# Four-layer graph network: hypergraph, GCN, attention diffusion and mean aggregation

A Trainium2 kernel in raw Bass, and a series of changes to it. Each change is traced through the code, then its result is given.

The kernel takes the rows of `x` in tiles of 128 partitions, four slots to a group, and runs four layers (`hyper`, `gcn`, `diffuse`, `mean`) over all groups, with `x_res` stored to `out` after each layer. Most fp32 matmul operands are split into a high part, mostly copied by ScalarE, and a low part, computed by VectorE or Pool; for most of these TensorE sums three products into the two PSUM banks of a slot. TensorE, ScalarE, VectorE and Pool all walk the same step list, `ORDERS[layer]` or `LAST[layer]`, and each performs its own part of a step; a name ending in `_n` works on the next group. Named semaphores order the engines: `i` or `nl(layer, g, t)` is the count that slot `t` of group `g` reaches, and a wait for that count minus `SLOTS` guards the reuse of a buffer. SP loads `x_in` and the adjacency ahead and stores `x_res` when `s["final"]` is raised.

## The inputs

The reference program's inputs, by name, type and shape:

~~~text
x: float32 [128, 64, 512]
adj: float32 [128, 64, 64]
L0_gnn_W1: float32 [1024, 512]
L0_gnn_b1: float32 [1024]
L0_gnn_gamma: float32 [1024]
L0_gnn_beta: float32 [1024]
L0_gnn_W2: float32 [512, 1024]
L0_gnn_b2: float32 [512]
L1_gnn_W1: float32 [512, 512]
L1_gnn_b1: float32 [512]
L1_gnn_W2: float32 [512, 512]
L1_gnn_b2: float32 [512]
L1_gnn_W3: float32 [512, 512]
L1_gnn_b3: float32 [512]
L2_gnn_Wv: float32 [512, 512]
L2_gnn_bv: float32 [512]
L2_gnn_aw: float32 [1024, 1]
L2_gnn_ab: float32 [1]
L2_gnn_Wk: float32 [3, 512, 512]
L2_gnn_bk: float32 [3, 512]
L3_gnn_W: float32 [512, 1024]
~~~

## The kernel

This version passes the check below. Parts that the changes do not touch are left out, as marked.

~~~python
from contextlib import ExitStack
import numpy as np
import concourse.bass as bass
from concourse import mybir
P = 128
SLOTS = 4
F32 = mybir.dt.float32
F32R = mybir.dt.float32r
ALU = mybir.AluOpType
ACT = mybir.ActivationFunctionType
AX_X = mybir.AxisListType.X
EPS_LN = 1e-5
EPS_ALPHA = 1e-12
EPS_DEG = 1e-6
LEAK = 0.2
def order_hyper():
    return [
        ("lin1", 0), ("adj0", 3), ("lin1", 1), ("mid", 0), ("resid", 0), ("lin1", 2), ("mid", 1), ("resid", 1),
        ("lin1", 3), ("mid", 2), ("resid", 2), ("mid", 3), ("resid", 3),
        ("adja", 0), ("adja", 1), ("lina", 0), ("adjb", 0), ("stats_n", 0), ("hprep_n", 0), ("lina", 1), ("adjb", 1),
        ("hprep_n", 1), ("norm_n", 0), ("hprep_n", 2), ("split_n", 0), ("hprep_n", 3), ("linb", 0), ("hyp_n", 0),
        ("adja", 2), ("stats_n", 1), ("norm_n", 1), ("split_n", 1), ("linb", 1), ("hyp_n", 1),
        ("adja", 3), ("lina", 2), ("adjb", 2), ("stats_n", 2), ("norm_n", 2), ("split_n", 2),
        ("lina", 3), ("adjb", 3), ("stats_n", 3), ("linb", 2), ("hyp_n", 2), ("norm_n", 3), ("split_n", 3),
        ("adj0_n", 0), ("linb", 3), ("hyp_n", 3), ("adj0_n", 1), ("adj0_n", 2),
    ]
def order_gcn():
    steps = []
    for c in range(3):
        for t in range(SLOTS):
            if c == 2 and t < 3:
                steps += [("asplit_n", t), ("split_n", t)]
            steps.append((f"lin{c}", t))
            if t == 0:
                steps.append((f"adj{c}", 3))
            else:
                steps.append((f"adj{c + 1}", t - 1) if c < 2 else ("adj0_n", t - 1))
            if c == 0:
                steps.append(("resid", t))
            if c == 1:
                steps += [("stats_n", t)] + ([("norm_n", t - 1)] if t else [])
            if c == 2 and t == 0:
                steps.append(("norm_n", 3))
            if c == 2 and t == 3:
                steps += [("asplit_n", 3), ("split_n", 3)]
    return steps
def order_diffuse():
    return [
        ("lin2", 0), ("tr", 3), ("sj", 0), ("lin2", 1), ("sj", 1), ("tt", 0), ("lin2", 2), ("sj", 2), ("tt", 1),
        ("lin2", 3), ("sj", 3), ("tt", 2), ("lin1", 0), ("resid", 0), ("tt", 3), ("adj1", 0), ("lin1", 1),
        ("adj1", 1), ("resid", 1), ("lin1", 2), ("adj1", 2), ("stats_n", 0), ("resid", 2),
        ("lin1", 3), ("adj1", 3), ("norm_n", 0), ("stats_n", 1), ("resid", 3),
        ("lin0", 0), ("adj0", 0), ("norm_n", 1), ("stats_n", 2), ("lin0", 1), ("adj0", 1), ("tr_n", 0),
        ("norm_n", 2), ("stats_n", 3), ("lin0", 2), ("adj0", 2), ("tr_n", 1), ("norm_n", 3),
        ("lin0", 3), ("adj0", 3), ("tr_n", 2),
    ]
def order_mean():
    return [
        ("wb", 0), ("tr", 3), ("asplit", 0), ("wb", 1), ("asplit", 1), ("resid", 0), ("wb", 2), ("asplit", 2),
        ("resid", 1), ("wb", 3), ("asplit", 3), ("resid", 2), ("resid", 3),
        ("wa", 0), ("stats_n", 0), ("ag", 0), ("norm_n", 0), ("wa", 1), ("stats_n", 1), ("ag", 1), ("norm_n", 1),
        ("tr_n", 0), ("wa", 2), ("stats_n", 2), ("ag", 2), ("norm_n", 2), ("tr_n", 1), ("wa", 3), ("stats_n", 3),
        ("ag", 3), ("norm_n", 3), ("tr_n", 2),
    ]
ORDERS = [order_hyper(), order_gcn(), order_diffuse(), order_mean()]
RENAMED = [{"hprep_n": None, "hyp_n": None}, {"asplit_n": None, "split_n": None, "adj0_n": "tr_n"}, {},
           {"stats_n": None, "norm_n": None, "tr_n": None}]
LAST = [[(ren.get(name, name), t) for name, t in order if ren.get(name, name)] for order, ren in zip(ORDERS, RENAMED)]
LAST[0] = [step for name, t in LAST[0] for step in ([("asplit_n", t)] if name == "split_n" else []) + [(name, t)]]
SPLIT_AFTER = [
# ... lines 71 to 76 left out
PLACE = [[0, 1, 2, 3], [4, 5, 0], [3, 2, 1], [4, 5]]
RAW = 4
def graph_stack(nc, x, adj, adj_t, w0a, w0b, gamma_c, b0a, beta_c, b0b, w1, b1, wv_t, bv_c, aw_c, ab, wk, bk, w3_t, out):
    rows, F = x.shape
    N = adj.shape[1]
    HID = w0a.shape[1]
    TILES = rows // P
    GROUPS = TILES // SLOTS
    KB = F // P
    assert 2 * N == P and HID == 2 * F and F == 512 and TILES % SLOTS == 0
    with ExitStack() as ctx:
        def sb(name, shape, dt=F32):
            return ctx.enter_context(nc.sbuf_tensor(name, shape, dt))
        def sem(name):
            return ctx.enter_context(nc.semaphore(name))
        def sems(prefix, names):
            return {k: sem(prefix + k) for k in names.split()}
# ... lines 94 to 116 left out
        bk_bc = sb("bk_bc", [P, F])
        ident = sb("ident", [P, P])
        ones = sb("ones", [P, P])
        block_ones = sb("block_ones", [P, P])
        spread = sb("spread", [P, 2, P])
        cols = sb("cols", [P, 29])
        gamma_col, beta_col = cols[:, 0:8], cols[:, 8:16]
        bv_col, aw_col, ab_col = cols[:, 16:20], cols[:, 20:28], cols[:, 28:29]
        consts = sb("consts", [P, 4])
        eps_ln = sb("eps_ln", [P, 1])
        half_neg, c_bias, cj_tmp = consts[:, 0:1], consts[:, 1:2], consts[:, 2:3]
        stats = sb("stats", [P, SLOTS, 12])
        moments = sb("moments", [P, SLOTS, 2])
        var_eps = sb("var_eps", [P, SLOTS])
        rstd = sb("rstd", [P, SLOTS])
        stats2 = sb("stats2", [P, SLOTS, 12])
        moments2 = sb("moments2", [P, SLOTS, 2])
        var_eps2 = sb("var_eps2", [P, SLOTS])
        rstd2 = sb("rstd2", [P, SLOTS])
        size = sb("size", [P, 4, SLOTS])
# ... lines 137 to 140 left out
        D_SUM, D_POS, D_ZERO, D_SAFE, D_INV, D_OUT, M_SUM, DM_SUM = range(8)
        score = sb("score", [P, 6, SLOTS])
        S_J, S_I, S_IB, S_SUM, S_EPS, S_INV = range(6)
        ps = ctx.enter_context(nc.psum_tensor("ps", [P, SLOTS, 2, F], F32))
        def edge(t):
            return wide[:, t, F:F + P]
        def diag(t):
            return wide[:, t, F + P:F + 2 * P]
        def f32(ap):
            return ap.bitcast(F32)
# ... lines 151 to 162 left out
        s2 = sems("l2_", "s_j s_i s_ib diag tr tr_hi tr_lo lin2 row2_hi row2_lo sj score leak exp alpha s_eps s_inv trans "
                         "tt tt_hi tt_lo adj1 row1_hi row1_lo adj0 biased")
        s3 = sems("l3_", "asplit_hi asplit_lo deg deg_max deg_inv tr tr_hi tr_lo wb row_hi row_lo wa ag scaled summed")
        def n(g, t):
            return g * SLOTS + t + 1
        def nl(layer, g, t):
            return g * SLOTS + (layer * TILES + t + 1)
        def target(layer, g, name):
            if not name.endswith("_n"):
                return layer, g
            return (layer + 1, 0) if isinstance(g, int) and g + 1 == GROUPS else (layer, g + 1)
        def first(g):
            return isinstance(g, int) and g == 0
        FULL = GROUPS - 1
        scores_blocks = [wv_t[k * P:(k + 1) * P, :] for k in range(KB)]
        layer_blocks = [
            [(PLACE[0][u], k, w0a[k * P:(k + 1) * P, u * F:(u + 1) * F]) for u in range(2) for k in range(KB)]
            + [(PLACE[0][2 + u], k, w0b[(u * KB + k) * P:(u * KB + k + 1) * P, :]) for u in range(2) for k in range(KB)],
            [(PLACE[1][c], k, w1[c][k * P:(k + 1) * P, :]) for c in range(3) for k in range(KB)],
            [(PLACE[2][c], k, wk[c, k * P:(k + 1) * P, :]) for c in (2, 1, 0) for k in range(KB)],
            [(PLACE[3][u], k, w3_t[(u * KB + k) * P:(u * KB + k + 1) * P, :]) for u in (1, 0) for k in range(KB)],
        ]
        split_blocks = [b for blocks in layer_blocks for b in blocks]
        block_end = [sum(len(b) for b in layer_blocks[:layer + 1]) for layer in range(4)]
        BETA0 = 2 * KB
        def start_block(eng, q):
            if q < KB:
                src = scores_blocks[q]
            else:
                src = split_blocks[q - KB][2]
                if q - RAW >= KB:
                    eng.wait_ge(s["raw_lo"], q - RAW - KB + 1)
                elif q >= RAW:
                    eng.wait_ge(s["spread_used"], 2 * (q - RAW) + 2)
            eng.dma_start(raw[:, q % RAW, :], src).then_inc(raw_loaded[q % RAW], 16)
        def wait_block(eng, q):
            eng.wait_ge(raw_loaded[q % RAW], 16 * (q // RAW + 1))
        block = ctx.enter_context(nc.Block())
        def groups(eng, layer, body):
            body(layer, 0, ORDERS[layer])
            with eng.Fori(1, GROUPS - 1) as g:
                body(layer, g, ORDERS[layer])
            body(layer, GROUPS - 1, LAST[layer])
# ... lines 206 to 210 left out
        def _(sp):
            def load_x(layer, g, t):
                if layer > 0 or not first(g):
                    sp.wait_ge(s["resid"], nl(layer, g, t) - SLOTS)
                if layer > 0:
                    sp.wait_ge(x_stored[t], 16 * ((layer - 1) * GROUPS + 1) + 16 * g)
                src = (x_tiles if layer == 0 else out_tiles)[bass.ds(g * SLOTS + t, 1)]
                sp.dma_start(x_in[:, t, :], src.rearrange("n p f -> p (n f)")).then_inc(x_loaded[t], 16)
            def load_adj(layer, g):
                before = layer - 1 if first(g) else layer
# ... lines 221 to 236 left out
            def store_x(layer, g, t):
                sp.wait_ge(s["final"], nl(layer, g, t))
                sp.dma_start(out_tiles[bass.ds(g * SLOTS + t, 1)].rearrange("n p f -> p (n f)"), x_res[:, t, :]
                             ).then_inc(x_stored[t], 16)
            sp.wait_ge(s["ready"], 1)
            load_adj(0, 0)
            for t in range(SLOTS):
                load_x(0, 0, t)
            for a, b, v in ((0, 8, gamma_c), (8, 16, beta_c), (16, 20, bv_c), (20, 28, aw_c)):
                sp.dma_start(cols[:, a:b], v).then_inc(s["cols_loaded"], 16)
            sp.dma_start(ab_col, ab.to_broadcast([P, 1])).then_inc(s["cols_loaded"], 16)
            for q in range(KB + BETA0):
                start_block(sp, q)
            for c in range(3):
                sp.dma_start(x_res[:, c, :], bk[c:c + 1, :].to_broadcast([P, F])).then_inc(s["bk_loaded"], 16)
            for u in range(2):
                sp.dma_start(b0a_bc[:, u, :], b0a[:, u * F:(u + 1) * F].to_broadcast([P, F])).then_inc(s["vec_loaded"], 16)
            sp.dma_start(b0b_bc[:], b0b.to_broadcast([P, F])).then_inc(s["vec_loaded"], 16)
            sp.dma_start(b1_bc[:], b1[2].to_broadcast([P, F])).then_inc(s["vec_loaded"], 16)
            for q in range(KB + BETA0, KB + block_end[0]):
                start_block(sp, q)
            def body(layer, g, order):
                nxt = target(layer, g, "_n")
                if nxt[0] < 4 and nxt[0] < 2:
                    load_adj(*nxt)
                if nxt[0] < 4:
                    for t in range(SLOTS):
                        load_x(*nxt, t)
                if nxt[0] in (2, 3):
                    load_adj(*nxt)
                for t in range(SLOTS):
                    store_x(layer, g, t)
# ... lines 269 to 273 left out
        def _(pe):
            def product(out_ap, lhs_hi, lhs_lo, rhs_hi, rhs_lo, start=True, stop=True):
                nc.tensor.matmul(out_ap, lhs_hi, rhs_hi, start=start, stop=False)
                nc.tensor.matmul(out_ap, lhs_hi, rhs_lo, start=False, stop=False)
                return nc.tensor.matmul(out_ap, lhs_lo, rhs_hi, start=False, stop=stop)
            def linear(bank, t, place, start=True, stop=True):
                for k in range(KB):
                    last = product(ps[:, t, bank, :], col_hi[:, t, k * P:(k + 1) * P], col_lo[:, t, k * P:(k + 1) * P],
                                   w_hi[:, place, k, :], w_lo[:, place, k, :],
                                   start=start and k == 0, stop=stop and k == KB - 1)
                return last
            def mix_transposed(t):
                for k in range(KB):
                    last = product(ps[:, t, 0, k * P:(k + 1) * P],
                                   row_hi[:, t, k * P:(k + 1) * P], row_lo[:, t, k * P:(k + 1) * P],
                                   adj_hi[:, t, :], adj_lo[:, t, :])
                return last
            def mix(bank, t, start=True):
                return product(ps[:, t, bank, :], adj_hi[:, t, :], adj_lo[:, t, :], row_hi[:, t, :], row_lo[:, t, :],
                               start=start)
            def transposes(t):
                for k in range(KB):
                    last = nc.tensor.transpose(ps[:, t, 0, k * P:(k + 1) * P], normed[:, t, k * P:(k + 1) * P], ident[:])
                return last
            def hyper(g, name, t, i):
# ... lines 299 to 306 left out
                if name == "adj0":
                    pe.wait_ge(s0["d_sum"], i)
                    pe.wait_ge(s["split_lo"], nl(0, g, t))
                    mix_transposed(t).then_inc(s0["adj0"], 1)
                if name == "lin1":
                    pe.wait_ge(s0["adj0_lo"], i)
# ... lines 313 to 316 left out
                    linear(0, t, PLACE[0][0])
                    linear(1, t, PLACE[0][1]).then_inc(s0["lin1"], 1)
                if name == "adja":
                    pe.wait_ge(s0["rowa_lo"], i)
                    mix_transposed(t).then_inc(s0["adja"], 1)
                if name == "lina":
                    pe.wait_ge(s0["adja_lo"], i)
                    linear(1, t, PLACE[0][2], stop=False)
                if name == "adjb":
                    pe.wait_ge(s0["rowb_lo"], i)
                    mix_transposed(t).then_inc(s0["adjb"], 1)
                if name == "linb":
                    pe.wait_ge(s0["adjb_lo"], i)
                    linear(1, t, PLACE[0][3], start=False).then_inc(s0["linb"], 1)
            def gcn(g, name, t, i):
                c = int(name[3])
                if name == "adj0":
                    pe.wait_ge(s["split_lo"], nl(1, g, t))
                    pe.wait_ge(s1["asplit_lo"], i)
                    if first(g):
                        pe.wait_ge(s0["adjb_lo"], n(FULL, t))
                elif name in ("adj1", "adj2"):
                    pe.wait_ge(s1[f"row{c - 1}_lo"], i)
# ... lines 340 to 348 left out
            def diffuse(g, name, t, i):
                if name == "tr":
                    pe.wait_ge(s["norm"], nl(2, g, t))
                    if first(g):
                        pe.wait_ge(s1["adj2_lo"], n(FULL, t))
                    transposes(t).then_inc(s2["tr"], 1)
                if name == "lin2":
# ... lines 356 to 375 left out
                if name == "adj0":
                    pe.wait_ge(s2["row1_lo"], i)
                    mix(1, t, start=False).then_inc(s2["adj0"], 1)
            def mean(g, name, t, i):
                if name == "tr":
                    pe.wait_ge(s["norm"], nl(3, g, t))
                    if not first(g):
                        pe.wait_ge(s3["summed"], i - SLOTS)
                    transposes(t).then_inc(s3["tr"], 1)
                if name == "wb":
                    pe.wait_ge(s3["tr_lo"], i)
                    pe.wait_ge(s["final"], nl(3, g, t) - SLOTS)
                    if first(g):
                        pe.wait_ge(s["raw_lo"], block_end[3])
                    linear(1, t, PLACE[3][1]).then_inc(s3["wb"], 1)
                if name == "wa":
                    linear(0, t, PLACE[3][0])
                if name == "ag":
                    pe.wait_ge(s3["row_lo"], i)
                    pe.wait_ge(s3["asplit_lo"], i)
                    mix(1, t).then_inc(s3["ag"], 1)
            WORK = [(hyper, ("hyp", "adj0", "lin1", "adja", "lina", "adjb", "linb")),
# ... lines 398 to 400 left out
            def body(layer, g, order):
                for name, t in order:
                    L, G = target(layer, g, name)
                    work, names = WORK[L]
                    if name.removesuffix("_n") in names:
                        work(G, name.removesuffix("_n"), t, n(G, t))
# ... lines 407 to 429 left out
        def _(act):
            def relu(out_ap, in_ap):
                return nc.scalar.activation(out_ap, in_ap, ACT.Relu)
            def copy(out_ap, in_ap):
                return nc.scalar.activation(out_ap, in_ap, ACT.Copy)
            def split_weights(b):
                place, k, _ = split_blocks[b]
                if BETA0 <= b < block_end[0]:
                    act.wait_ge(s["raw_scaled"], b - BETA0 + 1)
                else:
                    wait_block(act, KB + b)
                copy(w_hi[:, place, k, :], raw[:, (KB + b) % RAW, :]).then_inc(s["raw_hi"], 1)
            def split(layer, g, t):
                act.wait_ge(s["norm"], nl(layer, g, t))
                relu(normed[:, t, :], normed[:, t, :]).then_inc(s["relu"], 1)
                act.wait_ge(s["relu"], nl(layer, g, t))
                if layer == 0 and not first(g):
                    act.wait_ge(s0["adjb"], n(g, t) - SLOTS)
                elif layer == 1 and first(g):
                    act.wait_ge(s0["adjb"], n(FULL, t))
                elif layer == 1:
                    act.wait_ge(s1["adj2"], n(g, t) - SLOTS)
                copy(row_hi[:, t, :], normed[:, t, :]).then_inc(s["split_hi"], 1)
            def hyper(g, name, t, i):
                if name == "split":
                    split(0, g, t)
                if name == "hyp":
                    act.wait_ge(s0["hyp"], i)
                    if not first(g):
                        act.wait_ge(s0["dm_sum"], g)
                    nc.scalar.activation(adj_hi[:, t, :], ps[:, t, 0, 0:P], ACT.Copy,
                                         accum_out=deg[:, M_SUM, t:t + 1]).then_inc(s0["m_hi"], 1)
                if name in ("adj0", "adja", "adjb"):
                    act.wait_ge(s0[name], i)
                    copy(col_hi[:, t, :], ps[:, t, 0, :]).then_inc(s0[name + "_hi"], 1)
                if name == "lin1":
                    act.wait_ge(s0["affine"], i)
                    relu(wide[:, t, :], wide[:, t, :]).then_inc(s0["relu2"], 1)
                if name == "mid":
                    act.wait_ge(s0["norm2"], i)
                    copy(row_hi[:, t, :], wide[:, t, 0:F]).then_inc(s0["rowa_hi"], 1)
                if name == "adja":
                    copy(row_hi[:, t, :], wide[:, t, F:HID]).then_inc(s0["rowb_hi"], 1)
            def gcn(g, name, t, i):
                if name == "split":
                    split(1, g, t)
                if name == "asplit":
                    act.wait_ge(s["adj_loaded"], 32 * (GROUPS + 1) + 32 * g)
                    if first(g):
                        act.wait_ge(s0["adjb"], n(FULL, t))
                    else:
                        act.wait_ge(s1["adj2"], i - SLOTS)
# ... lines 482 to 505 left out
            def mean(g, name, t, i):
                if name == "tr":
                    act.wait_ge(s3["tr"], i)
                    relu(col_hi[:, t, :], ps[:, t, 0, :]).then_inc(s3["tr_hi"], 1)
                if name == "wb":
                    act.wait_ge(s3["wb"], i)
                    copy(row_hi[:, t, :], ps[:, t, 1, :]).then_inc(s3["row_hi"], 1)
                if name == "asplit":
                    act.wait_ge(s["adj_loaded"], 32 * (3 * GROUPS + 1) + 32 * g)
                    if first(g):
                        act.wait_ge(s2["adj0"], n(FULL, t))
                    else:
                        act.wait_ge(s3["ag"], i - SLOTS)
                    copy(adj_hi[:, t, :], adj_in[:, t, :]).then_inc(s3["asplit_hi"], 1)
            WORK = [hyper, gcn, diffuse, mean]
            def body(layer, g, order):
                last = isinstance(g, int) and g == GROUPS - 1 and layer < 3
                b = block_end[layer]
                if last:
                    if layer == 1:
                        act.wait_ge(s0["linb"], TILES)
                    if layer == 2:
                        act.wait_ge(s1["lin1"], TILES)
                    start_block(act, KB + b)
                for name, t in order:
                    L, G = target(layer, g, name)
                    WORK[L](G, name.removesuffix("_n"), t, n(G, t))
                    if last and layer == 0 and (name, t) == ("mid", 3):
                        for c in range(2):
                            act.dma_start(b0a_bc[:, c, :], b1[c].to_broadcast([P, F])).then_inc(s["b1_loaded"], 16)
                    if last and (name, t) in SPLIT_AFTER[layer]:
                        if b + 1 < block_end[layer + 1]:
# ... lines 538 to 543 left out
            for t in range(SLOTS - 1):
                hyper(0, "adj0", t, n(0, t))
            for b in range(block_end[0]):
                split_weights(b)
            for layer in range(4):
                groups(act, layer, body)
        @block.vector
        def _(dve):
            V = nc.vector
            def lo_of(out_ap, full, hi):
                return V.tensor_tensor(out_ap, full, f32(hi), ALU.subtract)
            def carry_wait():
                V.memset(consts[:, 3:4], 0.0)
            def statistics(layer, g, t):
                dve.wait_ge(x_loaded[t], 16 * (layer * GROUPS + 1) + 16 * g)
                V.bn_stats(stats[:, t, 0:6], x_in[:, t, :]).then_inc(s["stats"], 1)
                dve.wait_ge(s["stats"], nl(layer, g, t))
                carry_wait()
                V.bn_aggr(moments[:, t, :], stats[:, t, 0:6]).then_inc(s["moments"], 1)
            def normalise(layer, g, t):
                dve.wait_ge(s["rstd"], nl(layer, g, t))
                i = n(g, t)
                if layer == 0 and not first(g):
                    dve.wait_ge(s0["res_b"], i - SLOTS)
                if layer == 1 and first(g):
                    dve.wait_ge(s0["res_b"], n(FULL, t))
                if layer == 1 and not first(g) or layer == 2 and first(g):
                    dve.wait_ge(s["split_lo"], nl(layer, g, t) - SLOTS)
                if layer == 2 and not first(g):
                    dve.wait_ge(s2["tr"], i - SLOTS)
                if layer == 3:
                    dve.wait_ge(s2["tr"] if first(g) else s3["tr"], n(FULL, t) if first(g) else i - SLOTS)
                V.tensor_scalar(normed[:, t, :], x_in[:, t, :], moments[:, t, 0:1], rstd[:, t:t + 1],
                                ALU.subtract, ALU.mult).then_inc(s["norm"], 1)
            def hyper(g, name, t, i):
                if name == "stats":
# ... lines 580 to 589 left out
                if name == "hprep" and t == SLOTS - 1:
                    V.tensor_tensor(w_sum[:], adj_in[:, :, 0], adj_in[:, :, N], ALU.add).then_inc(s0["w_sum"], 1)
                    dve.wait_ge(s0["inc"], i)
                    V.tensor_scalar_max(size[:, 1, :], size[:, 0, :], 1.0).then_inc(s0["size_max"], 1)
# ... lines 594 to 612 left out
                if name == "hyp" and t == SLOTS - 1:
# ... lines 614 to 619 left out
                    V.scalar_tensor_tensor(deg[:, D_SAFE, :], deg[:, D_SUM, :], 0.0, deg[:, D_ZERO, :],
                                           ALU.max, ALU.add).then_inc(s0["d_safe"], 1)
                    dve.wait_ge(s0["d_safe"], g + 1)
                    V.reciprocal(deg[:, D_INV, :], deg[:, D_SAFE, :]).then_inc(s0["d_inv"], 1)
# ... lines 624 to 629 left out
                if name in ("adj0", "adja", "adjb"):
                    dve.wait_ge(s0[name + "_hi"], i)
                    lo_of(col_lo[:, t, :], ps[:, t, 0, :], col_hi[:, t, :]).then_inc(s0[name + "_lo"], 1)
                if name == "lin1":
                    dve.wait_ge(s0["lin1"], i)
                    if first(g):
                        dve.wait_ge(s["vec_loaded"], 64)
                    else:
                        dve.wait_ge(s0["rowb_lo"], i - SLOTS)
                    V.scalar_tensor_tensor(wide[:, t, :], ps[:, t, :, :].rearrange("p a f -> p (a f)"),
                                           deg[:, D_OUT, t:t + 1], b0a_bc[:].rearrange("p a f -> p (a f)"),
                                           ALU.mult, ALU.add).then_inc(s0["affine"], 1)
                if name == "mid":
                    dve.wait_ge(s0["relu2"], i)
                    for h in range(2):
                        V.bn_stats(stats2[:, t, 6 * h:6 * h + 6], wide[:, t, h * F:(h + 1) * F]).then_inc(s0["stats2"], 1)
                    dve.wait_ge(s0["stats2"], 2 * i)
                    carry_wait()
                    V.bn_aggr(moments2[:, t, :], stats2[:, t, :]).then_inc(s0["moments2"], 1)
                    dve.wait_ge(s0["rstd2"], i)
                    V.tensor_scalar(wide[:, t, :], wide[:, t, :], moments2[:, t, 0:1], rstd2[:, t:t + 1],
                                    ALU.subtract, ALU.mult).then_inc(s0["norm2"], 1)
                if name == "resid":
                    dve.wait_ge(s0["res_b"], i)
                    V.scalar_tensor_tensor(x_res[:, t, :], beta_bc[:], deg[:, DM_SUM, t:t + 1], x_res[:, t, :],
                                           ALU.mult, ALU.add).then_inc(s0["res_beta"], 1)
                if name == "linb":
                    dve.wait_ge(s0["linb"], i)
                    dve.wait_ge(s0["res_beta"], i)
                    V.scalar_tensor_tensor(x_res[:, t, :], ps[:, t, 1, :], deg[:, D_OUT, t:t + 1], x_res[:, t, :],
                                           ALU.mult, ALU.add).then_inc(s["final"], 1)
            def gcn(g, name, t, i):
                if name == "stats":
# ... lines 663 to 668 left out
                if name in ("lin0", "lin1"):
                    c = int(name[3])
                    dve.wait_ge(s1[name], i)
                    if c == 0 and first(g):
                        dve.wait_ge(s["b1_loaded"], 32)
                        dve.wait_ge(s0["rowb_lo"], n(FULL, t))
                    V.tensor_tensor(wide[:, t, 0:F], ps[:, t, 1, :], b0a_bc[:, c, :], ALU.add).then_inc(s1[f"bias{c}"], 1)
                    dve.wait_ge(s1[f"row{c}_hi"], i)
                    V.scalar_tensor_tensor(row_lo[:, t, :], wide[:, t, 0:F], 0.0, f32(row_hi[:, t, :]),
                                           ALU.max, ALU.subtract).then_inc(s1[f"row{c}_lo"], 1)
                if name == "lin2":
                    dve.wait_ge(s1[name], i)
                    dve.wait_ge(s["resid"], nl(1, g, t))
                    V.tensor_tensor(x_res[:, t, :], ps[:, t, 1, :], x_res[:, t, :], ALU.add).then_inc(s["final"], 1)
            def diffuse(g, name, t, i):
                if name == "stats":
# ... lines 685 to 704 left out
                if name == "sj":
# ... lines 706 to 709 left out
                    V.scalar_tensor_tensor(edge(t), ps[:, t, 0, 0:P], score[:, S_IB, t:t + 1], block_ones[:],
                                           ALU.add, ALU.mult).then_inc(s2["score"], 1)
                    dve.wait_ge(s2["score"], i)
                    V.scalar_tensor_tensor(edge(t), edge(t), LEAK, edge(t), ALU.mult, ALU.max).then_inc(s2["leak"], 1)
                    dve.wait_ge(s2["exp"], i)
                    if t == 0:
# ... lines 716 to 723 left out
                    dve.wait_ge(s2["s_inv"], i)
                    V.tensor_scalar(edge(t), edge(t), score[:, S_INV, t:t + 1], None, ALU.mult).then_inc(s2["trans"], 1)
                if name == "tt":
                    dve.wait_ge(s2["tt_hi"], i)
# ... lines 728 to 731 left out
                if name == "adj0":
                    dve.wait_ge(s2["adj0"], i)
                    V.tensor_tensor(wide[:, t, 0:F], ps[:, t, 1, :], bk_bc[:], ALU.add).then_inc(s2["biased"], 1)
                    dve.wait_ge(s2["biased"], i)
                    dve.wait_ge(s["resid"], nl(2, g, t))
                    V.scalar_tensor_tensor(x_res[:, t, :], wide[:, t, 0:F], 0.0, x_res[:, t, :], ALU.max, ALU.add
                                           ).then_inc(s["final"], 1)
            def mean(g, name, t, i):
                if name == "stats":
                    statistics(3, g, t)
                if name == "norm":
                    normalise(3, g, t)
                if name == "tr":
                    dve.wait_ge(s3["tr_hi"], i)
                    V.scalar_tensor_tensor(col_lo[:, t, :], ps[:, t, 0, :], 0.0, f32(col_hi[:, t, :]),
                                           ALU.max, ALU.subtract).then_inc(s3["tr_lo"], 1)
                if name == "wb":
                    dve.wait_ge(s3["row_hi"], i)
                    lo_of(row_lo[:, t, :], ps[:, t, 1, :], row_hi[:, t, :]).then_inc(s3["row_lo"], 1)
                if name == "asplit":
                    if t == 0:
                        dve.wait_ge(s["rows_loaded"], 32 * (g + 1))
                    V.reduce_sum(deg[:, D_SUM, t:t + 1], edge(t), AX_X).then_inc(s3["deg"], 1)
                if name == "asplit" and t == SLOTS - 1:
                    dve.wait_ge(s3["deg"], i)
                    V.tensor_scalar_max(deg[:, D_SAFE, :], deg[:, D_SUM, :], EPS_DEG).then_inc(s3["deg_max"], 1)
                    dve.wait_ge(s3["deg_max"], g + 1)
                    V.reciprocal(deg[:, D_OUT, :], deg[:, D_SAFE, :]).then_inc(s3["deg_inv"], 1)
                if name == "ag":
                    dve.wait_ge(s3["ag"], i)
                    dve.wait_ge(s3["deg_inv"], g + 1)
                    V.tensor_scalar(wide[:, t, 0:F], ps[:, t, 1, :], deg[:, D_OUT, t:t + 1], None, ALU.mult
                                    ).then_inc(s3["scaled"], 1)
                    dve.wait_ge(s3["scaled"], i)
                    V.tensor_tensor(wide[:, t, 0:F], ps[:, t, 0, :], wide[:, t, 0:F], ALU.add).then_inc(s3["summed"], 1)
                    dve.wait_ge(s3["summed"], i)
                    dve.wait_ge(s["resid"], nl(3, g, t))
                    V.scalar_tensor_tensor(x_res[:, t, :], wide[:, t, 0:F], 0.0, x_res[:, t, :], ALU.max, ALU.add
                                           ).then_inc(s["final"], 1)
            WORK = [hyper, gcn, diffuse, mean]
            def body(layer, g, order):
                for name, t in order:
                    L, G = target(layer, g, name)
                    WORK[L](G, name.removesuffix("_n"), t, n(G, t))
            dve.wait_ge(s["ready"], 1)
            dve.wait_ge(s["cols_loaded"], 16 * 5)
            for b in range(KB):
# ... lines 779 to 790 left out
            V.tensor_copy(vi_bc[:], ps[:, 1, 1, :])
            V.tensor_tensor(cj_tmp, ps[:, 2, 1, 0:1], ab_col, ALU.add).then_inc(s["vec_const"], 1)
            dve.wait_ge(s["vec_const"], 1)
            V.tensor_tensor(c_bias, ps[:, 3, 1, 0:1], cj_tmp, ALU.add).then_inc(s["vec_out"], 1)
            for t in range(SLOTS):
                hyper(0, "hyp", t, n(0, t))
            for t in range(SLOTS - 1):
                hyper(0, "adj0", t, n(0, t))
            for j in range(2):
                V.tensor_scalar(spread[:, j, :], ones[:], beta_col[:, j:j + 1], None, ALU.mult).then_inc(s["spread"], 1)
            for j in range(2 * KB):
                q = KB + BETA0 + j
# ... lines 803 to 812 left out
        def _(pool):
            Q = nc.gpsimd
            def lo_of(out_ap, full, hi):
                return Q.tensor_tensor(out_ap, full, f32(hi), ALU.subtract)
            def split_weights(b):
                place, k, _ = split_blocks[b]
                pool.wait_ge(s["raw_hi"], b + 1)
                lo_of(w_lo[:, place, k, :], raw[:, (KB + b) % RAW, :], w_hi[:, place, k, :]).then_inc(s["raw_lo"], 1)
            def reciprocal_deviation(layer, g, t):
                pool.wait_ge(s["moments"], nl(layer, g, t))
                if layer > 0 or not first(g):
                    pool.wait_ge(s["norm"], nl(layer, g, t) - SLOTS)
                Q.tensor_tensor(var_eps[:, t:t + 1], moments[:, t, 1:2], eps_ln[:], ALU.add
                                ).then_inc(s["var_eps"], 1)
                pool.wait_ge(s["var_eps"], nl(layer, g, t))
                Q.tensor_tensor(rstd[:, t:t + 1], var_eps[:, t:t + 1], half_neg, ALU.pow).then_inc(s["rstd"], 1)
            def split(layer, g, t):
                pool.wait_ge(s["split_hi"], nl(layer, g, t))
                lo_of(row_lo[:, t, :], normed[:, t, :], row_hi[:, t, :]).then_inc(s["split_lo"], 1)
            def stored(layer, g, t):
                if layer > 0 or not first(g):
                    pool.wait_ge(x_stored[t], 16 * layer * GROUPS + 16 * g)
            def hyper(g, name, t, i):
                if name == "stats":
                    reciprocal_deviation(0, g, t)
                if name == "split":
                    split(0, g, t)
                if name == "mid":
                    pool.wait_ge(s0["moments2"], i)
                    Q.tensor_tensor(var_eps2[:, t:t + 1], moments2[:, t, 1:2], eps_ln[:], ALU.add
                                    ).then_inc(s0["var_eps2"], 1)
                    pool.wait_ge(s0["var_eps2"], i)
                    Q.tensor_tensor(rstd2[:, t:t + 1], var_eps2[:, t:t + 1], half_neg, ALU.pow).then_inc(s0["rstd2"], 1)
                    pool.wait_ge(s0["rowa_hi"], i)
                    lo_of(row_lo[:, t, :], wide[:, t, 0:F], row_hi[:, t, :]).then_inc(s0["rowa_lo"], 1)
                if name == "resid":
                    stored(0, g, t)
                    if first(g) and t == 0:
                        pool.wait_ge(s["vec_loaded"], 64)
                    pool.wait_ge(s["relu"], i)
                    Q.tensor_tensor(x_res[:, t, :], x_in[:, t, :], normed[:, t, :], ALU.add).then_inc(s["resid"], 1)
                    pool.wait_ge(s["resid"], i)
                    Q.tensor_tensor(x_res[:, t, :], x_res[:, t, :], b0b_bc[:], ALU.add).then_inc(s0["res_b"], 1)
                if name == "adja":
                    pool.wait_ge(s0["rowb_hi"], i)
                    lo_of(row_lo[:, t, :], wide[:, t, F:HID], row_hi[:, t, :]).then_inc(s0["rowb_lo"], 1)
            def gcn(g, name, t, i):
                if name == "stats":
                    reciprocal_deviation(1, g, t)
                if name == "split":
                    split(1, g, t)
                if name == "asplit":
                    pool.wait_ge(s1["asplit_hi"], i)
                    lo_of(adj_lo[:, t, :], adj_in[:, t, :], adj_hi[:, t, :]).then_inc(s1["asplit_lo"], 1)
                if name == "resid":
                    stored(1, g, t)
                    pool.wait_ge(s["norm"], nl(1, g, t))
                    Q.tensor_tensor(x_res[:, t, :], x_in[:, t, :], b1_bc[:], ALU.add).then_inc(s["resid"], 1)
            def diffuse(g, name, t, i):
                if name == "stats":
                    reciprocal_deviation(2, g, t)
                if name == "resid":
                    stored(2, g, t)
                    pool.wait_ge(s["norm"], nl(2, g, t))
                    Q.tensor_tensor(x_res[:, t, :], x_in[:, t, :], ones[:, 0:1].to_broadcast([P, F]), ALU.mult).then_inc(s["resid"], 1)
            def mean(g, name, t, i):
                if name == "stats":
                    reciprocal_deviation(3, g, t)
                if name == "resid":
                    stored(3, g, t)
                    pool.wait_ge(s["norm"], nl(3, g, t))
                    Q.tensor_tensor(x_res[:, t, :], x_in[:, t, :], ones[:, 0:1].to_broadcast([P, F]), ALU.mult).then_inc(s["resid"], 1)
                if name == "asplit":
                    pool.wait_ge(s3["asplit_hi"], i)
                    lo_of(adj_lo[:, t, :], adj_in[:, t, :], adj_hi[:, t, :]).then_inc(s3["asplit_lo"], 1)
            WORK = [hyper, gcn, diffuse, mean]
            def body(layer, g, order):
                last = isinstance(g, int) and g == GROUPS - 1 and layer < 3
                b = block_end[layer]
                for name, t in order:
                    L, G = target(layer, g, name)
                    WORK[L](G, name.removesuffix("_n"), t, n(G, t))
                    if last and (name, t) in SPLIT_AFTER[layer]:
                        split_weights(b)
                        b += 1
            Q.memset(adj_in[:], 0.0)
            Q.memset(ones[:], 1.0)
            Q.memset(eps_ln[:], EPS_LN)
            Q.memset(ident[:], 0.0)
            Q.memset(block_ones[:], 0.0)
            Q.memset(half_neg, -0.5).then_inc(s["pool_const"], 1)
            pool.wait_ge(s["pool_const"], 1)
            for h in range(2):
                Q.memset(block_ones[h * N:(h + 1) * N, h * N:(h + 1) * N], 1.0).then_inc(s["pool_const"], 1)
            pool.wait_ge(s["pool_const"], 3)
            Q.affine_select(out=ident[:], in_=ident[:], compare_op=ALU.not_equal, fill=1.0, base=0,
                            pattern=[[-1, P]], channel_multiplier=1).then_inc(s["ready"], 1)
            for t in range(SLOTS):
                hyper(0, "stats", t, n(0, t))
            for t in range(SLOTS):
                hyper(0, "split", t, n(0, t))
            for b in range(block_end[0]):
                split_weights(b)
            pool.wait_ge(s["bk_loaded"], 48)
            Q.tensor_tensor(bk_bc[:], x_res[:, 0, :], x_res[:, 1, :], ALU.add).then_inc(s["bk_sum"], 1)
            pool.wait_ge(s["bk_sum"], 1)
            Q.tensor_tensor(bk_bc[:], bk_bc[:], x_res[:, 2, :], ALU.add).then_inc(s["bk_sum"], 1)
            for layer in range(4):
                groups(pool, layer, body)
def kernel(x, adj, L0_gnn_W1, L0_gnn_b1, L0_gnn_gamma, L0_gnn_beta, L0_gnn_W2, L0_gnn_b2, L1_gnn_W1, L1_gnn_b1,
# ... lines 923 to 926 left out
    def a(v):
        return np.ascontiguousarray(v)
    def row(v):
        return a(np.asarray(v).reshape(1, -1))
    def columns(v):
        return a(np.asarray(v).reshape(-1, P).T)
# ... lines 933 to 946 left out
    ins = {k: nc.dram_tensor(k, v.shape, mybir.dt.from_np(v.dtype), kind="ExternalInput").ap() for k, v in arrays.items()}
    out = nc.dram_tensor("out", arrays["x"].shape, F32, kind="ExternalOutput").ap()
# ... lines 949 to 954 left out
~~~

## The check

Each version is built for the chip and then run in the instruction-level simulator with its race detector on. The run must end, and the outputs must be finite and agree with the reference within bounds. A version can fail by a data race (a PSUM bank conflict among them), a semaphore race, a deadlock, NaN or inf, wrong values, a read of memory that it has not written, or a refusal by the build. The simulator fills memory that was never written with NaN and refuses most reads of bytes that still belong to an earlier tile.

## Change 1, to the kernel above

~~~diff
--- before.py
+++ after.py
@@ -174,6 +174,8 @@
         def first(g):
             return isinstance(g, int) and g == 0
         FULL = GROUPS - 1
+        def settle(eng):
+            eng.wait_ge(s["ready"], 1)
         scores_blocks = [wv_t[k * P:(k + 1) * P, :] for k in range(KB)]
         layer_blocks = [
             [(PLACE[0][u], k, w0a[k * P:(k + 1) * P, u * F:(u + 1) * F]) for u in range(2) for k in range(KB)]
@@ -557,8 +559,8 @@
             def statistics(layer, g, t):
                 dve.wait_ge(x_loaded[t], 16 * (layer * GROUPS + 1) + 16 * g)
                 V.bn_stats(stats[:, t, 0:6], x_in[:, t, :]).then_inc(s["stats"], 1)
+                settle(dve)
                 dve.wait_ge(s["stats"], nl(layer, g, t))
-                carry_wait()
                 V.bn_aggr(moments[:, t, :], stats[:, t, 0:6]).then_inc(s["moments"], 1)
             def normalise(layer, g, t):
                 dve.wait_ge(s["rstd"], nl(layer, g, t))
@@ -643,8 +645,8 @@
                     dve.wait_ge(s0["relu2"], i)
                     for h in range(2):
                         V.bn_stats(stats2[:, t, 6 * h:6 * h + 6], wide[:, t, h * F:(h + 1) * F]).then_inc(s0["stats2"], 1)
+                    settle(dve)
                     dve.wait_ge(s0["stats2"], 2 * i)
-                    carry_wait()
                     V.bn_aggr(moments2[:, t, :], stats2[:, t, :]).then_inc(s0["moments2"], 1)
                     dve.wait_ge(s0["rstd2"], i)
                     V.tensor_scalar(wide[:, t, :], wide[:, t, :], moments2[:, t, 0:1], rstd2[:, t:t + 1],
@@ -819,10 +821,11 @@
                 pool.wait_ge(s["raw_hi"], b + 1)
                 lo_of(w_lo[:, place, k, :], raw[:, (KB + b) % RAW, :], w_hi[:, place, k, :]).then_inc(s["raw_lo"], 1)
             def reciprocal_deviation(layer, g, t):
+                settle(pool)
                 pool.wait_ge(s["moments"], nl(layer, g, t))
                 if layer > 0 or not first(g):
                     pool.wait_ge(s["norm"], nl(layer, g, t) - SLOTS)
-                Q.tensor_tensor(var_eps[:, t:t + 1], moments[:, t, 1:2], eps_ln[:], ALU.add
+                Q.tensor_scalar(var_eps[:, t:t + 1], moments[:, t, 1:2], EPS_LN, 1.0, ALU.add, ALU.mult
                                 ).then_inc(s["var_eps"], 1)
                 pool.wait_ge(s["var_eps"], nl(layer, g, t))
                 Q.tensor_tensor(rstd[:, t:t + 1], var_eps[:, t:t + 1], half_neg, ALU.pow).then_inc(s["rstd"], 1)
@@ -872,9 +875,10 @@
                 if name == "stats":
                     reciprocal_deviation(2, g, t)
                 if name == "resid":
+                    settle(pool)
                     stored(2, g, t)
                     pool.wait_ge(s["norm"], nl(2, g, t))
-                    Q.tensor_tensor(x_res[:, t, :], x_in[:, t, :], ones[:, 0:1].to_broadcast([P, F]), ALU.mult).then_inc(s["resid"], 1)
+                    Q.tensor_copy(x_res[:, t, :], x_in[:, t, :]).then_inc(s["resid"], 1)
             def mean(g, name, t, i):
                 if name == "stats":
                     reciprocal_deviation(3, g, t)
~~~

The change drops `carry_wait()` before both `bn_aggr` calls, adds `settle` waits on `s["ready"]` ahead of existing waits, and gives `reciprocal_deviation` an immediate-operand `tensor_scalar` and `diffuse` a `tensor_copy`. Two things are to be checked: whether each `bn_aggr` starts only after the `bn_stats` writes it reads have completed, and whether the new Pool instructions start only after `s["moments"]` and `s["norm"]` reach their targets.

`bn_stats` for slot `t` writes `stats[:, t, 0:6]` and raises `s["stats"]` by 1. Slots run 0 to 3 in each group, so `nl(layer, g, t)` is reached by that slot's own instruction. In `mid` two `bn_stats` fill columns 0:6 and 6:12 and raise `s0["stats2"]` twice, against a wait for `2 * i`, 8 for slot 3 of group 0. Both waits still stand directly above `bn_aggr`. The dropped memset wrote only `consts[:, 3:4]`, outside `half_neg`, `c_bias` and `cj_tmp`. VectorE has already passed `dve.wait_ge(s["ready"], 1)`, so `settle(dve)` adds no new condition, and `bn_aggr` reads finished data.

Pool raises `s["ready"]` with its own `affine_select`, behind `pool_const` waits of 1 and 3 that 1 + 2 memsets meet, and before its first `stats` step. `settle(pool)` therefore cannot block for good. The waits for `s["moments"]` and `s["norm"]` follow it, and the `tensor_scalar` gives (variance + `EPS_LN`) × 1.0. In `diffuse`, `tensor_copy` stays behind `stored(2, g, t)` and `s["norm"]`, and still raises `s["resid"]`, which `load_x` awaits.

Verdict: it passes the check.

Result: the version passed the check.

## Change 2, to the kernel above

This one passes the check and is taken as given; later changes start from it.

~~~diff
--- before.py
+++ after.py
@@ -15,14 +15,14 @@
 LEAK = 0.2
 def order_hyper():
     return [
-        ("lin1", 0), ("adj0", 3), ("lin1", 1), ("mid", 0), ("resid", 0), ("lin1", 2), ("mid", 1), ("resid", 1),
-        ("lin1", 3), ("mid", 2), ("resid", 2), ("mid", 3), ("resid", 3),
-        ("adja", 0), ("adja", 1), ("lina", 0), ("adjb", 0), ("stats_n", 0), ("hprep_n", 0), ("lina", 1), ("adjb", 1),
-        ("hprep_n", 1), ("norm_n", 0), ("hprep_n", 2), ("split_n", 0), ("hprep_n", 3), ("linb", 0), ("hyp_n", 0),
-        ("adja", 2), ("stats_n", 1), ("norm_n", 1), ("split_n", 1), ("linb", 1), ("hyp_n", 1),
-        ("adja", 3), ("lina", 2), ("adjb", 2), ("stats_n", 2), ("norm_n", 2), ("split_n", 2),
-        ("lina", 3), ("adjb", 3), ("stats_n", 3), ("linb", 2), ("hyp_n", 2), ("norm_n", 3), ("split_n", 3),
-        ("adj0_n", 0), ("linb", 3), ("hyp_n", 3), ("adj0_n", 1), ("adj0_n", 2),
+        ("lin1", 0), ("adj0", 3), ("lin1", 1), ("mid", 0), ("midsplit", 0), ("lin1", 2), ("mid", 1), ("midsplit", 1),
+        ("lin1", 3), ("adja", 0), ("mid", 2), ("adja", 1), ("midsplit", 2), ("mid", 3), ("lina", 0), ("adjb", 0),
+        ("midsplit", 3), ("resid", 0), ("lina", 1), ("adjb", 1), ("resid", 1), ("adja", 2), ("residb", 0), ("linb", 0),
+        ("resid", 2), ("adja", 3), ("hprep_n", 0), ("hprep_n", 1), ("hprep_n", 2), ("hprep_n", 3), ("resid", 3),
+        ("residb", 1), ("linb", 1), ("stats_n", 0), ("hyp_n", 0), ("hyp_n", 1), ("stats_n", 1), ("lina", 2), ("adjb", 2),
+        ("norm_n", 0), ("split_n", 0), ("norm_n", 1), ("split_n", 1), ("lina", 3), ("residb", 2), ("stats_n", 2),
+        ("adjb", 3), ("adj0_n", 0), ("residb", 3), ("linb", 2), ("hyp_n", 2), ("norm_n", 2), ("split_n", 2),
+        ("stats_n", 3), ("adj0_n", 1), ("linb", 3), ("hyp_n", 3), ("norm_n", 3), ("split_n", 3), ("adj0_n", 2),
     ]
 def order_gcn():
     steps = []
@@ -465,7 +465,7 @@
                 if name == "lin1":
                     act.wait_ge(s0["affine"], i)
                     relu(wide[:, t, :], wide[:, t, :]).then_inc(s0["relu2"], 1)
-                if name == "mid":
+                if name == "midsplit":
                     act.wait_ge(s0["norm2"], i)
                     copy(row_hi[:, t, :], wide[:, t, 0:F]).then_inc(s0["rowa_hi"], 1)
                 if name == "adja":
@@ -564,9 +564,9 @@
                 dve.wait_ge(s["rstd"], nl(layer, g, t))
                 i = n(g, t)
                 if layer == 0 and not first(g):
-                    dve.wait_ge(s0["res_b"], i - SLOTS)
+                    dve.wait_ge(s["resid"], i - SLOTS)
                 if layer == 1 and first(g):
-                    dve.wait_ge(s0["res_b"], n(FULL, t))
+                    dve.wait_ge(s["resid"], n(FULL, t))
                 if layer == 1 and not first(g) or layer == 2 and first(g):
                     dve.wait_ge(s["split_lo"], nl(layer, g, t) - SLOTS)
                 if layer == 2 and not first(g):
@@ -843,6 +843,7 @@
                                     ).then_inc(s0["var_eps2"], 1)
                     pool.wait_ge(s0["var_eps2"], i)
                     Q.tensor_tensor(rstd2[:, t:t + 1], var_eps2[:, t:t + 1], half_neg, ALU.pow).then_inc(s0["rstd2"], 1)
+                if name == "midsplit":
                     pool.wait_ge(s0["rowa_hi"], i)
                     lo_of(row_lo[:, t, :], wide[:, t, 0:F], row_hi[:, t, :]).then_inc(s0["rowa_lo"], 1)
                 if name == "resid":
~~~

## Change 3, on top of change 2

~~~diff
--- before.py
+++ after.py
@@ -649,7 +649,7 @@
                     dve.wait_ge(s0["rstd2"], i)
                     V.tensor_scalar(wide[:, t, :], wide[:, t, :], moments2[:, t, 0:1], rstd2[:, t:t + 1],
                                     ALU.subtract, ALU.mult).then_inc(s0["norm2"], 1)
-                if name == "resid":
+                if name == "residb":
                     dve.wait_ge(s0["res_b"], i)
                     V.scalar_tensor_tensor(x_res[:, t, :], beta_bc[:], deg[:, DM_SUM, t:t + 1], x_res[:, t, :],
                                            ALU.mult, ALU.add).then_inc(s0["res_beta"], 1)
~~~

The change moves VectorE's addition of `beta_bc` times `DM_SUM` into `x_res` from the `resid` step to the later `residb` step. Two things are to be checked: whether `deg[:, DM_SUM, t:t + 1]` still holds the current group's value when each `residb` runs, for slots 1 to 3 among the next group's steps, and whether `s0["res_beta"]` is raised for slot `t` before VectorE's `linb` waits on it.

ScalarE's `hyp` waits for `s0["dm_sum"]` ≥ `g` before it overwrites `deg[:, M_SUM, t:t + 1]`, so `DM_SUM` is made from the `M_SUM` row once per group. The next group's row is complete only after ScalarE's `hyp_n` for slot 3, step 57 of the 60. The last `residb`, for slot 3, is step 49. Between them ScalarE must pass `split_n` for slot 2 at step 53, which waits for `s["norm"]` from VectorE's `norm_n` at step 52. VectorE's queue is strict FIFO (the Trainium skill, "PSUM — Partial Sum Buffer"), so every `residb` has read its column before that row can be complete, and each reads the current group's value.

`residb` for slots 0 to 3 stands at steps 23, 32, 45 and 49, and `linb` at 24, 33, 50 and 56. `residb` waits for `s0["res_b"]` ≥ `i`, which Pool raises in `resid` at steps 18, 21, 25 and 31. It then raises `s0["res_beta"]` once per slot, in slot order, so the count reaches at least `i` for `linb`'s wait for `i`. `LAST[0]` keeps `residb`, since `RENAMED[0]` drops only `hprep_n` and `hyp_n`.

Verdict: it passes the check.

Result: the version passed the check.

## Change 4, on top of change 2

~~~diff
--- before.py
+++ after.py
@@ -465,7 +465,7 @@
                 if name == "lin1":
                     act.wait_ge(s0["affine"], i)
                     relu(wide[:, t, :], wide[:, t, :]).then_inc(s0["relu2"], 1)
-                if name == "midsplit":
+                if name == "mid":
                     act.wait_ge(s0["norm2"], i)
                     copy(row_hi[:, t, :], wide[:, t, 0:F]).then_inc(s0["rowa_hi"], 1)
                 if name == "adja":
@@ -564,9 +564,9 @@
                 dve.wait_ge(s["rstd"], nl(layer, g, t))
                 i = n(g, t)
                 if layer == 0 and not first(g):
-                    dve.wait_ge(s["resid"], i - SLOTS)
+                    dve.wait_ge(s0["res_b"], i - SLOTS)
                 if layer == 1 and first(g):
-                    dve.wait_ge(s["resid"], n(FULL, t))
+                    dve.wait_ge(s0["res_b"], n(FULL, t))
                 if layer == 1 and not first(g) or layer == 2 and first(g):
                     dve.wait_ge(s["split_lo"], nl(layer, g, t) - SLOTS)
                 if layer == 2 and not first(g):
@@ -843,7 +843,6 @@
                                     ).then_inc(s0["var_eps2"], 1)
                     pool.wait_ge(s0["var_eps2"], i)
                     Q.tensor_tensor(rstd2[:, t:t + 1], var_eps2[:, t:t + 1], half_neg, ALU.pow).then_inc(s0["rstd2"], 1)
-                if name == "midsplit":
                     pool.wait_ge(s0["rowa_hi"], i)
                     lo_of(row_lo[:, t, :], wide[:, t, 0:F], row_hi[:, t, :]).then_inc(s0["rowa_lo"], 1)
                 if name == "resid":
~~~

The change keeps the new layer-0 order, puts the `row_hi` and `row_lo` splits back under `mid`, and makes `normalise` wait on `s0["res_b"]` again. Two things are to be checked: whether Pool's wait on `s0["rowa_hi"]` inside `mid` can always be met with `adja` steps interleaved between `mid` steps, and whether `s0["res_b"]` reaches each target before VectorE needs it in `normalise`.

Inside `mid` for slot `t`, Pool waits for `s0["moments2"]`, raises `s0["rstd2"]`, and only then waits for `s0["rowa_hi"]`. VectorE answers `rstd2` by raising `s0["norm2"]`; ScalarE answers `norm2` with the copy that raises `rowa_hi`. All three parts lie in the same step and none depends on a later one. `adja` for slots 0 to 3 stands at steps 10, 12, 22 and 26, after its own `mid` at 4, 7, 11 and 14. So `adja` for slot 0 needs `s0["rowa_lo"]` = 1 from step 4, and `mid` for slot 2 at step 11 waits for no later `adja`. The wait is met for all four slots.

Pool's `resid` raises `s["resid"]`, waits for it, and then issues the add with `b0b_bc` that raises `s0["res_b"]`, once per slot at steps 18, 21, 25 and 31. `normalise` runs at steps 40, 42, 52 and 58 and waits for `i - SLOTS`, or `n(FULL, t)` on entering layer 1. Both are counts that the current group's `resid` for that slot supplies earlier in the list. Since `res_b` follows `resid`, the old `normed` has also been read.

Verdict: it passes the check.

Result: the version passed the check.
